# A change to a kernel

A Trainium2 kernel in raw Bass. Each change is traced through the code before it is run; then its result is given, and at the end why.

## The inputs

From the reference program:

~~~python
kernel_name = 'mk_seq_postln_d1_jaxref_r4_17ef04'
~~~

The reference program's inputs, by name, type and shape:

~~~text
L0_attn_x: float32 [32, 512, 256]
L0_attn_Wk: float32 [256, 256]
L0_attn_Wv: float32 [256, 256]
L0_attn_Wr: float32 [256, 256]
L0_attn_Wo: float32 [256, 256]
L0_attn_spatial_decay: float32 [256]
L0_attn_spatial_first: float32 [256]
L0_attn_mix_k: float32 [256]
L0_attn_mix_v: float32 [256]
L0_attn_mix_r: float32 [256]
L0_ffn_attention_mask: float32 [4, 1, 1024, 1024]
L0_ffn_position_ids: int32 [4, 1024]
L0_ffn_router_w: float32 [256, 1]
L0_ffn_router_b: float32 [1]
L0_ffn_wq: float32 [256, 256]
L0_ffn_wk: float32 [256, 256]
L0_ffn_wv: float32 [256, 256]
L0_ffn_wo: float32 [256, 256]
L0_ffn_w1: float32 [256, 1024]
L0_ffn_w2: float32 [1024, 256]
L0_ffn_ln1: float32 [256]
L0_ffn_ln2: float32 [256]
~~~

## The kernel

This version passes the check below. Parts that the changes do not touch are left out, as marked.

~~~python
import concourse.bass as bass
from concourse import mybir
from contextlib import ExitStack
import numpy as np
def rwkv_then_selected_block_kernel(nc, x_tok, x_chan, w_attn, columns, mask_rows, positions,
                                    router_w, router_b, w_qk, w_v, w_o, w_up, w_down,
                                    out):
    fp32 = mybir.dt.float32
    i32 = mybir.dt.int32
    u32 = mybir.dt.uint32
    ALU = mybir.AluOpType
    ACT = mybir.ActivationFunctionType
    AX = mybir.AxisListType
    P = 128
    B, T, C = x_tok.shape
    CC = C // P
    TJ = T // P
    HALF = C // 4
    EPS = 1e-5
    RING = 4
    DEN_EXP = 32
    LN2 = 0.6931471805599453
    K = T // 8
    KC = K - 1
    NP = B // 2
# ... lines 26 to 38 left out
    with ctx:
        def sb(name, shape, dt=fp32):
            return ctx.enter_context(nc.sbuf_tensor(name, shape, dt))
        def sem(name):
            return ctx.enter_context(nc.semaphore(name))
# ... lines 44 to 49 left out
        ident = sb("ident", [P, P])
        cols = sb("cols", [P, 4 * CC + 3])
        uw = cols[:, 0:2 * CC].rearrange("p (a c) -> p a c", c=CC)
        gains = cols[:, 2 * CC:4 * CC].rearrange("p (a c) -> p a c", c=CC)
# ... lines 54 to 56 left out
        rwb = sb("rwb", [P, C])
# ... lines 58 to 62 left out
        lnbias = sb("lnbias", [P, 2])
        MEAN, VAR, DOT, VE, VN, S1, S2 = range(7)
        stats_all = sb("stats_all", [P, B, TJ, 7])
        weights = sb("weights", [P, TJ * B])
        tokval = sb("tokval", [P, B, TJ, 2])
        ptok = sb("ptok", [P, MB, TJ], i32)
        ARENA = 34000
        arena = sb("arena", [P, ARENA])
        top = [0]
        def place(*shape):
            n = 1
            for s in shape:
                n *= s
            a = arena[:, top[0]:top[0] + n]
            top[0] += n
            assert top[0] <= ARENA, top[0]
            if len(shape) == 2:
                a = a.rearrange("p (a b) -> p a b", b=shape[1])
            elif len(shape) == 3:
                a = a.rearrange("p (a b c) -> p a b c", b=shape[1], c=shape[2])
            return a
        def both(*shape):
            return [place(*shape), place(*shape)]
# ... lines 86 to 92 stand in the diff
        ab = both(2 * CC, T)
        aa = [x[:, 0:CC, :] for x in ab]
        bb = [x[:, CC:2 * CC, :] for x in ab]
        ld = both(CC, T)
        gg = both(CC, T)
        junk = place(TJ, C)
        diff = place(T)
        st6 = both(TJ, 6)
        stat = both(TJ, 7)
        nm = both(TJ)
        ps = ctx.enter_context(nc.psum_tensor("ps", [P, 8, 512], fp32))
        psK, psR, psV = ps[:, 0:2, :], ps[:, 2:4, :], ps[:, 4:6, :]
        psY = ps[:, 6:8, :].rearrange("p a (j c) -> p (a j) c", c=C)
        wseq = [sb("wseq0", [B, T]), sb("wseq1", [B, T])]
        topv = sb("topv", [B, K])
        topi = sb("topi", [B, K], u32)
        topf = sb("topf", [B, K])
        ones = sb("ones", [B, P])
        slots4 = sb("slots4", [B, 4, K])
        bcol = sb("bcol", [P, 3])
        bcol_i = sb("bcol_i", [P, 1], i32)
        sel = sb("sel", [P, 4, NP])
        row_i = sb("row_i", [P, NP], i32)
        msk_i = sb("msk_i", [P, NP], i32)
        slotval = sb("slotval", [P, NP, 2])
# ... lines 118 to 120 left out
        trg = sb("trg", [P, 2, NP, HD // 2])
        blk = sb("blk", [P, P // HD])
        bm = sb("bm", [P, 2])
# ... lines 124 to 130 stand in the diff
        xsel = place(NP, C)
        x1 = place(NP, C)
        mall = place(NP, K)
        after_mall = top[0]
        ib = place(NP, 2 * K)
        oh = place(NP, TJ, P)
        mrow = [place(T) for _ in range(RING)]
# ... lines 138 to 146 stand in the diff
        rtmp = place(2 * C)
        qT = both(CC, P)
        kblk = [place(CC, 2 * P) for _ in range(2)]
        sc = place(H, K)
        mx = both(H)
        pT = both(H // 2, P)
# ... lines 153 to 169 stand in the diff
        edges_zero = sem("edges_zero")
        ident_made = sem("ident_made")
        consts_made = sem("consts_made")
# ... lines 173 to 194 left out
        y_added = sem("y_added")
# ... lines 196 to 203 left out
        values_kept = sem("values_kept")
# ... lines 205 to 225 left out
        x_made = sem("x_made")
# ... lines 227 to 232 left out
        mall_done = sem("mall_done")
# ... lines 234 to 240 left out
        rope_done = sem("rope_done")
# ... lines 242 to 254 left out
        o_done = sem("o_done")
        o_turned = sem("o_turned")
        oT_done = sem("oT_done")
# ... lines 258 to 263 stand in the diff
        h2T_done = sem("h2T_done")
        up_ready = sem("up_ready")
        gelu_done = sem("gelu_done")
# ... lines 267 to 270 left out
        fbn_done = sem("fbn_done")
        fag_done = sem("fag_done")
        fvar_done = sem("fvar_done")
# ... lines 274 to 280 stand in the diff
        out_v = out.rearrange("b (p j) c -> b p j c", j=TJ)
        out_rows = out.rearrange("b t c -> (b t) c")
        def rstd_of(tile, at):
            return tile[:, at.n:at.n + 1] if isinstance(at.n, int) else tile[:, bass.ts(at.n, 1)]
# ... lines 285 to 292 stand in the diff
            for k in range(RING):
                period(At(0, k))
            with eng.Fori(1, B // RING) as i:
                for k in range(RING):
                    period(At(i, k))
            for k in range(DEPTH):
                period(At(B // RING, k))
        class At:
            def __init__(self, i, k, ring=RING):
                self.i, self.k, self.ring = i + k // ring, k % ring, ring
                self.n = self.i * ring + self.k
                self.par, self.turn = self.k % 2, self.i * (ring // 2) + self.k // 2
            def back(self, d):
                return At(self.i, self.k - d, self.ring)
            def exists(self):
                return not isinstance(self.n, int) or 0 <= self.n < B
            def below(self, count):
                return not isinstance(self.n, int) or self.n < count
            def is_pair(self, back):
                return not isinstance(self.n, int) or 0 <= self.n - back < NP
            def had(self, d):
                return not isinstance(self.n, int) or self.n >= d
        def pairs(eng, period):
            for k in range(RING):
                period(At(0, k))
# ... lines 318 to 324 stand in the diff
                step(At(0, k, 2))
            with eng.Fori(1, count // 2 - 1) as i:
                for k in range(2):
# ... lines 328 to 330 left out
        def ahead(eng, period):
            for k in range(RING):
                period(At(0, k))
            with eng.Fori(1, NP // RING - 1) as i:
# ... lines 335 to 338 left out
        def plain(eng, step):
            for k in range(RING):
                step(At(0, k))
            with eng.Fori(1, NP // RING) as i:
                for k in range(RING):
                    step(At(i, k))
        @block.sync
        def _(sp):
            sp.dma_start(cols[:, :], columns).then_inc(small_in, 16)
            sp.dma_start(rwb[:, :], router_w.rearrange("(a c) -> a c", a=1).to_broadcast([P, C])).then_inc(small_in, 16)
            sp.dma_start(ptok[:, :, :], positions.rearrange("(b t) a -> b (t a)", b=MB)[:, 0:T].rearrange("b (p j) -> p b j", j=TJ)).then_inc(pos_in, 16)
            sp.dma_start(rbb[:, :], router_b.rearrange("(a c) -> a c", a=1).to_broadcast([P, 1])).then_inc(small_in, 16)
            def load_channels(s):
                if s.had(RING):
                    sp.wait_ge(r_ready, s.n - (RING - 1))
                else:
                    sp.wait_ge(edges_zero, 2 * RING)
                sp.dma_start(xs[s.k][0:HALF, 1:T], x_chan[s.n, 0:HALF, 0:T - 1]).then_inc(chan_in[s.k], 16)
# ... lines 357 to 370 stand in the diff
            for k in range(RING):
                period(At(0, k))
            for dst, src in ((wqk, w_qk), (wv, w_v), (wo, w_o), (wup, w_up), (wdn, w_down)):
                sp.dma_start(dst[:, :, :], src.rearrange("(c p) o -> p c o", p=P)).then_inc(w2_in, 16)
# ... lines 375 to 381 stand in the diff
            g = nc.gpsimd
            g.memset(ident[:, :], 0.0).then_inc(ident_made, 1)
            pool.wait_ge(ident_made, 1)
            g.affine_select(out=ident[:, :], in_=ident[:, :], compare_op=ALU.not_equal, fill=1.0,
# ... lines 386 to 389 left out
            g.memset(lnbias[:, 0:1], -DEN_EXP * LN2).then_inc(consts_made, 1)
            g.memset(lnbias[:, 1:2], 1e-6).then_inc(consts_made, 1)
# ... lines 392 to 403 left out
            def wait_apart(semaphore, value):
                pool.wait_ge(semaphore, value)
                if not isinstance(value, int):
                    g.tensor_tensor(tick[:, :], mhalf[:, 0:1], phalf[:, 0:1], ALU.add)
# ... lines 408 to 421 left out
            def log_sum_of(s):
                pool.wait_ge(ls_done, s.n + 1)
                g.tensor_tensor(ld[s.par][:, :, :], ld[s.par][:, :, :], er[s.par][:, :, :], ALU.add).then_inc(sum_done, 1)
            def scale_of(s):
# ... lines 426 to 428 left out
                g.tensor_tensor(stat[s.par][:, :, S1:S2 + 1], stat[s.par][:, :, VE:VN + 1], mhalf[:, 0:2 * TJ].rearrange("p (j a) -> p j a", a=2), ALU.pow).then_inc(s2_done, 1)
            differences_of(At(0, 0))
            mixes_of(At(0, 0))
            def period(at):
                nxt = at.back(-1)
                if nxt.exists():
                    differences_of(nxt)
                if nxt.exists():
                    mixes_of(nxt)
                if at.had(1) and at.back(1).exists():
                    log_sum_of(at.back(1))
                if at.had(3) and at.back(3).exists():
# ... lines 441 to 443 left out
            with pool.Fori(1, B // RING - 1) as i:
                for k in range(RING):
                    period(At(i, k))
            for k in range(RING + DEPTH):
                period(At(B // RING - 1, k))
            def store_group(n):
                pool.wait_ge(outr_done, n + 1)
                for q in range(GP * n, GP * (n + 1)):
                    g.indirect_dma_start(out_rows, bass.IndirectOffsetOnAxis(ap=row_i[:, q:q + 1], axis=0),
                                         outr[:, q, :], None).then_inc(scattered, 16)
# ... lines 454 to 467 stand in the diff
                if g_ >= 1:
                    store_group(g_ - 1)
            store_group(NG - 1)
            pool.wait_ge(scattered, 16 * NP)
        @block.tensor
        def _(pe):
            mm = nc.tensor.matmul
            def projections(s):
                pe.wait_ge(mixed, s.n + 1)
                for m, ps, ready, used in ((0, psK, k_ready, ek_done), (1, psV, v_ready, ekv_done), (2, psR, r_ready, er_done)):
                    if s.had(1):
                        pe.wait_ge(used, s.n)
                    for o in range(CC):
                        for c in range(CC):
                            rhs = xm[s.par][:, m, :] if c == 0 else xc[s.k][:, c, :]
                            last = mm(ps[:, o, :], wa[:, m, c, o * P:(o + 1) * P], rhs, start=(c == 0), stop=(c == CC - 1))
                    last.then_inc(ready, 1)
            def outputs(s):
                pe.wait_ge(g_ready, s.n + 1)
                if s.had(1):
                    pe.wait_ge(y_added, s.n)
                for j in range(TJ):
                    for c in range(CC):
                        last = mm(psY[:, j, :], gg[s.par][:, c, j * P:(j + 1) * P], wa[:, 3, c, :], start=(c == 0), stop=(c == CC - 1))
                last.then_inc(y_ready, 1)
            def period(at):
                if at.exists():
                    projections(at)
                if at.had(2) and at.back(2).exists():
# ... lines 497 to 502 left out
            pe.wait_ge(y_added, B)
            for j in range(TJ):
                last = nc.tensor.transpose(ps[0:B, 7, j * P:(j + 1) * P], weights[:, j * B:(j + 1) * B], ident[:, :])
            last.then_inc(w_turned, 1)
            def slots_turn(i):
                for h in range(2):
                    last = mm(ps[h * K:(h + 1) * K, 5 + i // 2, i * NP:(i + 1) * NP], slots4[:, i, :], ident[0:B, h:B:2], start=True, stop=True)
# ... lines 510 to 513 left out
            for i in range(4):
                pe.wait_ge(spread_made, i + 1)
                mm(ps[:, i, :], ones[:, :], spread[0:B, i, :], start=True, stop=True).then_inc(ib_ready, 1)
            pe.wait_ge(slots_ready, 1)
            slots_turn(2)
            slots_turn(3).then_inc(slots_turned, 1)
            def pick_values(at):
# ... lines 521 to 531 stand in the diff
                if at.had(2):
                    pe.wait_ge(mt_copied, at.n - 1)
                for j in range(TJ):
                    last = nc.tensor.transpose(ps[:, at.par, j * P:(j + 1) * P],
                                               mrow[at.k].rearrange("p (q j) -> p j q", j=TJ)[:, j, :], ident[:, :])
                last.then_inc(mt_turned, 1)
            def mask_pick(at):
                pe.wait_ge(mt_copied, at.n + 1)
                if at.had(2):
                    pe.wait_ge(mall_done, at.n - 1)
                for j in range(TJ):
                    last = mm(ps[:, 2 + at.par, 0:P], mrt[at.par][:, j, :], oh[:, at.n, j, :], start=(j == 0), stop=(j == TJ - 1))
# ... lines 544 to 548 left out
            def mask_period(at):
                if at.back(-1).below(NP):
# ... lines 551 to 553 left out
            def project_qk(at):
                pe.wait_ge(hnT_done, at.n + 1)
                if at.had(1):
                    pe.wait_ge(rope_done, at.n)
                for c in range(CC):
                    last = mm(ps[:, 7, :], hnT[at.par][:, c, :], wqk[:, c, :], start=(c == 0), stop=(c == CC - 1))
# ... lines 560 to 573 left out
            def o_turn(at):
                pe.wait_ge(o_done, at.n + 1)
                if at.had(1):
                    pe.wait_ge(x1_done, at.n)
# ... lines 578 to 580 left out
            def hn_turn(at):
# ... lines 582 to 585 left out
                for c in range(CC):
                    last = nc.tensor.transpose(ps[:, 5, c * P:(c + 1) * P], hn[at.par][:, c * P:(c + 1) * P], ident[:, :])
                last.then_inc(hn_turned, 1)
            def scores(at):
# ... lines 590 to 593 left out
                for b in range(2):
                    for c in range(CC):
                        for t in range(4):
                            rows = slice(32 * t, 32 * t + 32)
                            keys = kblk[at.par][rows, c, :].rearrange("p (h k) -> p h k", h=2)
                            last = mm(ps[b * K:(b + 1) * K, t, c * P:(c + 1) * P].rearrange("p (h k) -> p h k", h=2),
                                      qT[at.par][rows, c, b * K:(b + 1) * K], keys[:, :, b * K:(b + 1) * K], start=True, stop=True)
                last.then_inc(scores_ready, 1)
            def qk_turn(at, hn_before):
                pe.wait_ge(rope_done, at.n + 1)
                pe.wait_ge(hnT_done, hn_before)
                for c in range(4):
                    last = nc.tensor.transpose(ps[:, 5, c * P:(c + 1) * P], rq[at.par][:, c * P:(c + 1) * P], ident[:, :])
                last.then_inc(qk_turned, 1)
            def values(at, v_before):
                pe.wait_ge(pT_done, at.n + 1)
                pe.wait_ge(vblk_done, v_before)
                for b in range(2):
                    for hp in range(H // 2):
                        last = mm(ps[b * K:(b + 1) * K, 4, hp * 34:(hp + 1) * 34], pT[at.par][:, hp % 4 * CC + hp // 4, b * K:(b + 1) * K],
                                  vblk[at.k][:, b, hp * 34:(hp + 1) * 34], start=True, stop=True)
                last.then_inc(pv_ready, 1)
            def project_o(at):
                pe.wait_ge(oT_done, at.n + 1)
# ... lines 618 to 623 stand in the diff
                if at.is_pair(2):
                    p_turn(at.back(2))
                if at.below(NP):
                    project_v(at)
                if at.is_pair(3):
                    o_turn(at.back(3))
                if at.back(-1).below(NP):
                    hn_turn(at.back(-1))
                if at.is_pair(1):
# ... lines 633 to 653 stand in the diff
                    if g.had(1):
                        pe.wait_ge(gelu_done, FC // 2 * (g.n - 1) + k + 1)
                    for h in range(2):
                        f = 2 * k + h
                        for c in range(CC):
                            last = mm(ps[:, k, h * GP * P:(h + 1) * GP * P], wup[:, c, f * P:(f + 1) * P],
                                      h2T[:, c, bass.ts(g.n, GP * P)], start=(c == 0), stop=(c == CC - 1))
                    last.then_inc(up_ready, 1)
            def down(g):
# ... lines 663 to 665 left out
                for i in range(GP):
                    for f in range(FC):
                        last = mm(ps[:, 4 + g.par, i * C:(i + 1) * C], uT[g.par][:, f, i * P:(i + 1) * P], wdn[:, f, :],
                                  start=(f == 0), stop=(f == FC - 1))
                last.then_inc(dn_ready, 1)
            def mlp_period(g):
                if g.back(-1).below(NG):
# ... lines 673 to 676 left out
        @block.scalar
        def _(act):
# ... lines 679 to 681 left out
            a.activation(euw[:, :, :], uw, ACT.Exp, scale=1.0 / T).then_inc(eu_made, 1)
            act.wait_ge(consts_made, 5)
            def exp_k_of(s):
# ... lines 685 to 687 left out
                a.activation(ek[s.par][:, :, :], psK[:, :, :], ACT.Exp).then_inc(ek_done, 1)
            def exp_r_of(s):
# ... lines 690 to 692 left out
                a.activation(er[s.par][:, :, :], psR[:, :, :], ACT.Exp, scale=-1.0).then_inc(er_done, 1)
            def ln_den_of(s):
# ... lines 695 to 697 left out
                a.activation(ld[s.par][:, :, :], bb[s.par][:, :, :], ACT.Ln, scale=2.0 ** -DEN_EXP).then_inc(ld_done, 1)
            def ln_gate_of(s):
                act.wait_ge(clamp_done, s.n + 1)
                a.activation(er[s.par][:, :, :], er[s.par][:, :, :], ACT.Ln, bias=1.0).then_inc(ls_done, 1)
            def reciprocal_of(s):
                act.wait_ge(sum_done, s.n + 1)
                a.activation(ld[s.par][:, :, :], ld[s.par][:, :, :], ACT.Exp, scale=-1.0, bias=lnbias[:, 0:1]).then_inc(rec_done, 1)
# ... lines 705 to 715 stand in the diff
                if at.had(1) and at.back(1).exists():
                    reciprocal_of(at.back(1))
                if at.exists():
# ... lines 719 to 721 left out
                if at.had(3) and at.back(3).exists():
# ... lines 723 to 725 left out
            for i in range(4):
                act.wait_ge(ib_ready, i + 1)
                a.activation(ib[:, 4 * i:4 * i + 4, :].rearrange("p n k -> p (n k)"), ps[:, i, :], ACT.Copy).then_inc(ib_copied, 1)
# ... lines 729 to 731 left out
            def mask_copy(at):
# ... lines 733 to 735 left out
                a.activation(mrt[at.par].rearrange("p c k -> p (c k)"), ps[:, at.par, :], ACT.Copy).then_inc(mt_copied, 1)
            def square_of(at):
                act.wait_ge(x_made, at.n + 1)
                if at.had(2):
                    act.wait_ge(ssq_done, at.n - 1)
                a.activation(squares[at.par], xsel[:, at.n, :], ACT.Square, accum_out=rstd_of(ssq, at)).then_inc(ssq_done, 1)
# ... lines 742 to 744 left out
            plain(act, slot_period)
            act.wait_ge(ssq_done, NP)
            a.activation(rstd[:, :], ssq[:, :], ACT.Ln, scale=1.0 / C, bias=lnbias[:, 1:2]).then_inc(rstd_done, 1)
            act.wait_ge(rstd_done, 1)
            a.activation(rstd[:, :], rstd[:, :], ACT.Exp, scale=-0.5).then_inc(rstd_done, 1)
# ... lines 750 to 756 left out
            def v_copy(at):
# ... lines 758 to 760 left out
                for b in range(2):
                    for h in range(2):
                        dst = vblk[at.k][h * K:(h + 1) * K, b, :].rearrange("p (n d) -> p n d", d=34)[:, :, h * HD:(h + 1) * HD]
                        src = ps[b * K:(b + 1) * K, 4, 0:C].rearrange("p (n d) -> p n d", d=2 * HD)[:, :, h * HD:(h + 1) * HD]
                        last = a.activation(dst, src, ACT.Copy)
                last.then_inc(vblk_done, 1)
            def exp_p(at):
# ... lines 768 to 770 left out
                a.activation(pr[at.par][:, :, 0:KC], sc[:, :, 0:KC], ACT.Exp).then_inc(exp_done, 1)
            def q_copy(at):
# ... lines 773 to 775 left out
                a.activation(qT[at.par].rearrange("p c k -> p (c k)"), ps[:, 5, 0:CC * P], ACT.Copy).then_inc(qT_done, 1)
            def k_copy(at):
                for h in range(2):
                    last = a.activation(kblk[at.par][:, :, h * P:(h + 1) * P], ps[:, 5, CC * P:2 * CC * P].rearrange("p (c k) -> p c k", c=CC),
                                        ACT.Copy, scale=bm[:, h:h + 1])
                last.then_inc(kblk_done, 1)
            def pT_copy(at):
# ... lines 783 to 785 left out
                a.activation(pT[at.par].rearrange("p n k -> p (n k)"), ps[:, 0:2, :].rearrange("p b k -> p (b k)"), ACT.Copy).then_inc(pT_done, 1)
            def oT_copy(at):
                act.wait_ge(o_turned, at.n + 1)
# ... lines 789 to 795 stand in the diff
                    v_copy(at)
                if at.is_pair(3):
                    oT_copy(at.back(3))
                if at.back(-1).below(NP):
                    hnT_copy(at.back(-1))
# ... lines 801 to 823 stand in the diff
                for k in range(FC // 2):
                    act.wait_ge(up_ready, FC // 2 * g.n + k + 1)
                    a.activation(uT[g.par][:, 2 * k:2 * k + 2, :].rearrange("p f n -> p (f n)"), ps[:, k, :], ACT.Gelu_apprx_tanh).then_inc(gelu_done, 1)
            by_twos(act, NG, gelu_of)
        @block.vector
        def _(dve):
# ... lines 830 to 838 left out
            v.tensor_scalar(bcol[:, 1:2], bcol[:, 0:1], float(T), None, ALU.mult)
            v.tensor_scalar(bcol[:, 2:3], bcol[:, 0:1], float(MB - 1), 2048.0, ALU.min, ALU.mult)
            for j in range(TJ):
                v.tensor_scalar(tcol[:, j:j + 1], bcol[:, 0:1], float(TJ), float(j), ALU.mult, ALU.add)
            dve.wait_ge(pos_in, 16)
            v.tensor_copy(tokval[:, 0:MB, :, 1], ptok[:, :, :])
            v.tensor_copy(tokval[:, MB:B, :, 1], ptok[:, MB - 1, :].unsqueeze(1).to_broadcast([P, B - MB, TJ])).then_inc(b_made, 1)
# ... lines 846 to 848 left out
            v.reduce_sum(bm[:, :], blk[:, :].rearrange("p (n h) -> p h n", h=2), AX.X).then_inc(bm_made, 1)
            for c in range(CC):
                v.tensor_scalar(ewb[:, c, :], ewb[:, c, :], euw[:, 1, c:c + 1], None, ALU.mult).then_inc(ewb_made, 1)
            v.bn_stats(rwst[:, 0:6], rwb[:, :]).then_inc(rw_chain, 1)
# ... lines 853 to 855 left out
            v.tensor_scalar(rwb[:, :], rwb[:, :], rwst[:, 6:7], None, ALU.subtract).then_inc(rw_chain, 1)
            dve.wait_ge(rw_chain, 3)
            dve.wait_ge(ewb_made, 1 + CC)
            def recurrence_of(s):
# ... lines 860 to 862 left out
                v.tensor_tensor(ekv[:, :, :], ek[par][:, :, :], psV[:, :, :], ALU.mult).then_inc(ekv_done, 1)
# ... lines 864 to 867 left out
                for c in range(CC):
                    v.tensor_tensor_scan(bb[par][:, c, 1:T], ewb[:, c, 0:T - 1], ek[par][:, c, 0:T - 1], 0.0, ALU.mult, ALU.add)
                dve.wait_ge(ekv_done, s.n + 1)
                for c in range(CC):
                    last = v.tensor_tensor_scan(aa[par][:, c, 1:T], ewb[:, c, 0:T - 1], ekv[:, c, 0:T - 1], 0.0, ALU.mult, ALU.add)
                last.then_inc(scan_done, 1)
                dve.wait_ge(scan_done, s.n + 1)
                for c in range(CC):
                    last = v.scalar_tensor_tensor(bb[par][:, c, :], ek[par][:, c, :], euw[:, 0, c:c + 1], bb[par][:, c, :], ALU.mult, ALU.add)
                last.then_inc(den_done, 1)
                for c in range(CC):
                    last = v.scalar_tensor_tensor(aa[par][:, c, :], ekv[:, c, :], euw[:, 0, c:c + 1], aa[par][:, c, :], ALU.mult, ALU.add)
# ... lines 880 to 883 left out
            def gate_of(s):
# ... lines 885 to 889 left out
                for c in range(CC):
                    last = v.tensor_tensor(gg[par][:, c, :].rearrange("p (j q) -> p q j", j=TJ),
                                           aa[par][:, c, :].rearrange("p (q j) -> p q j", j=TJ),
                                           ld[par][:, c, :].rearrange("p (q j) -> p q j", j=TJ), ALU.mult)
                last.then_inc(g_ready, 1)
# ... lines 895 to 910 stand in the diff
                last.then_inc(aggr_done, 1)
                dve.wait_ge(aggr_done, s.n + 1)
                v.tensor_scalar(stat[par][:, :, VE], stat[par][:, :, VAR], EPS, None, ALU.add)
                v.tensor_scalar(stat[par][:, :, VN], stat[par][:, :, VAR], 1.0 + EPS / 4, EPS * EPS / 4, ALU.mult, ALU.add).then_inc(t2_done, 1)
            def shift_of(s):
                dve.wait_ge(s2_done, s.n + 1)
                v.scalar_tensor_tensor(nm[s.par][:, :], stat[s.par][:, :, MEAN], -1.0, stat[s.par][:, :, S2], ALU.mult, ALU.mult).then_inc(nm_done, 1)
                v.tensor_copy(stats_all[:, s.n, :, :], stat[s.par][:, :, :]).then_inc(stats_kept, 1)
            def period(at):
                if at.exists():
                    recurrence_of(at)
                if at.exists():
                    clamp_of(at)
                if at.had(1) and at.back(1).exists():
                    gate_of(at.back(1))
                if at.had(3) and at.back(3).exists():
                    shift_of(at.back(3))
                if at.had(2) and at.back(2).exists():
# ... lines 929 to 931 left out
            def link(ins):
                n_chain[0] += 1
                ins.then_inc(dve_chain, 1)
                dve.wait_ge(dve_chain, n_chain[0])
            dve.wait_ge(stats_kept, B)
            link(v.tensor_tensor(weights[:, :].rearrange("p (j b) -> p b j", j=TJ), stats_all[:, :, :, DOT], stats_all[:, :, :, S1], ALU.mult))
            v.tensor_scalar(weights[:, :], weights[:, :], rbb[:, 0:1], None, ALU.add).then_inc(w_ready, 1)
            link(v.tensor_tensor(tokval[:, :, :, 0], stats_all[:, :, :, VN], stats_all[:, :, :, S2], ALU.mult))
            link(v.tensor_tensor(tokval[:, :, :, 0], tokval[:, :, :, 0], stats_all[:, :, :, S1], ALU.mult))
            dve.wait_ge(w_turned, 1)
            link(v.tensor_copy(wseq[0][:, :].rearrange("b (p j) -> b j p", j=TJ), ps[0:B, 7, :].rearrange("b (j p) -> b j p", j=TJ)))
            for r in range(K // 8):
                eight = slice(8 * r, 8 * r + 8)
                link(v.max(topv[:, eight], wseq[r % 2][:, :]))
                link(v.max_index(topi[:, eight], topv[:, eight], wseq[r % 2][:, :]))
                if r < K // 8 - 1:
                    link(v.match_replace(wseq[1 - r % 2][:, :], topv[:, eight], wseq[r % 2][:, :], NEG))
            link(v.tensor_copy(topf[:, :], topi[:, :]))
            v.tensor_scalar(slots4[:, 0, :], topf[:, :], bcol[0:B, 1:2], None, ALU.add)
            v.tensor_scalar(slots4[:, 1, :], topf[:, :], 2.0, bcol[0:B, 2:3], ALU.mult, ALU.add).then_inc(idx_listed, 1)
            for i in range(4):
                v.tensor_tensor(spread[0:B, i, :].rearrange("b (n k) -> b n k", k=K), topf[:, :].unsqueeze(1).to_broadcast([B, B // 4, K]),
                                ident[0:B, i * B // 4:(i + 1) * B // 4].unsqueeze(2).to_broadcast([B, B // 4, K]), ALU.mult).then_inc(spread_made, 1)
            dve.wait_ge(idx_turned, 1)
            v.tensor_copy(row_i[:, :], ps[:, 5, 0:NP]).then_inc(idx_ready, 1)
            v.tensor_copy(msk_i[:, :], ps[:, 5, NP:2 * NP]).then_inc(idx_ready, 1)
            link(v.tensor_scalar(slots4[:, 3, :], topv[:, :], topv[:, K - 1:K], -1.0, ALU.is_gt, ALU.mult))
            v.tensor_scalar(slots4[:, 3, :], slots4[:, 3, :], 2.0, None, ALU.add)
            v.tensor_copy(slots4[:, 2, 0:KC], topv[:, 0:KC])
            v.memset(slots4[:, 2, KC:K], 0.0).then_inc(slots_ready, 1)
# ... lines 962 to 964 left out
            for par in range(2):
                v.memset(pr[par][:, :, KC:K], 0.0).then_inc(zeros_made, 1)
            dve.wait_ge(zeros_made, RING + 2)
            for k in range(RING):
                for h in range(2):
                    v.memset(vblk[k][h * K:(h + 1) * K, :, :].rearrange("p b (n d) -> p (b n) d", d=34)[:, :, 32 + h:33 + h], 1.0).then_inc(zeros_made, 1)
            dve.wait_ge(slots_turned, 1)
            v.tensor_copy(sel[:, 2:4, :].rearrange("p a n -> p (a n)"), ps[:, 6, 2 * NP:4 * NP]).then_inc(sel_made, 1)
            dve.wait_ge(sel_made, 1)
            def one_hot(at):
                v.tensor_tensor(oh[:, at.n, :, :], ib[:, at.n, :].unsqueeze(1).to_broadcast([P, TJ, P]),
# ... lines 976 to 984 stand in the diff
                if at.back(-2).below(NP):
                    one_hot(at.back(-2))
                keep_values(at)
# ... lines 988 to 993 left out
            dve.wait_ge(values_kept, NP)
            dve.wait_ge(inv_made, HD // 2)
            HF = HD // 2
            link(v.tensor_tensor(ang[:, :].rearrange("p (n d) -> p n d", d=HF), slotval[:, :, 1].unsqueeze(2).to_broadcast([P, NP, HF]),
                                 inv[:, :].unsqueeze(1).to_broadcast([P, NP, HF]), ALU.mult))
            v.tensor_scalar(trn[:, 0, :], ang[:, :], TWO_PI_INV, 0.25, ALU.mult, ALU.add)
            link(v.tensor_scalar(trn[:, 1, :], ang[:, :], TWO_PI_INV, None, ALU.mult))
            link(v.tensor_scalar(trn[:, :, :], trn[:, :, :], MAGIC, MAGIC, ALU.add, ALU.subtract))
            trf = trg[:, :, :, :].rearrange("p a n d -> p a (n d)")
            twice = ang[:, :].unsqueeze(1).to_broadcast([P, 2, NP * HF])
            link(v.scalar_tensor_tensor(trf, trn[:, :, :], -C1, twice, ALU.mult, ALU.add))
            link(v.scalar_tensor_tensor(trf, trn[:, :, :], -C2, trf, ALU.mult, ALU.add))
            link(v.scalar_tensor_tensor(trf, trn[:, :, :], -C3, trf, ALU.mult, ALU.add))
            link(v.tensor_scalar(trf[:, 0, :], trf[:, 0, :], HALF_PI, None, ALU.add))
            v.tensor_scalar(trn[:, :, :], trf, PI, -PI, ALU.min, ALU.max).then_inc(ang_ready, 1)
            def mask_keep(at):
                dve.wait_ge(mm_done, at.n + 1)
                for b in range(2):
                    block = slice(b * K, (b + 1) * K)
                    last = v.tensor_copy(mall[block, at.n, :], ps[block, 2 + at.par, block])
                last.then_inc(mall_done, 1)
# ... lines 1015 to 1018 left out
            plain(dve, slot_period)
            mask_keep(At(NP // RING, -1))
            dve.wait_ge(rstd_done, 2)
            dve.wait_ge(mall_done, NP)
            dve.wait_ge(sin_done, 1)
            def normed(at):
# ... lines 1025 to 1030 stand in the diff
                    dve.wait_ge(exp_done, at.n)
                mask = mall[:, at.n, :].unsqueeze(1).unsqueeze(1).to_broadcast([P, 4, 4, K])
                v.tensor_tensor(sc.rearrange("p (t h) k -> p t h k", t=4), ps[:, 0:4, 0:256].rearrange("p t (h k) -> p t h k", k=K),
                                mask, ALU.add).then_inc(s_done, 1)
                dve.wait_ge(s_done, at.n + 1)
                v.tensor_reduce(mx[at.par], sc[:, :, 0:KC], AX.X, ALU.max).then_inc(mx_done, 1)
                dve.wait_ge(mx_done, at.n + 1)
                v.tensor_tensor(sc[:, :, 0:KC], sc[:, :, 0:KC], mx[at.par].unsqueeze(2).to_broadcast([P, H, KC]),
                                ALU.subtract).then_inc(sub_done, 1)
            def rope(at):
# ... lines 1041 to 1046 left out
                cos = trg[:, 0, at.n, :].unsqueeze(1)
                sin = trg[:, 1, at.n, :].unsqueeze(1)
                v.tensor_tensor(dst, src, cos.unsqueeze(1).to_broadcast([P, 2 * H, 2, HF]), ALU.mult)
                for half in range(2):
                    last = v.tensor_tensor(tmp[:, :, half, :], src[:, :, 1 - half, :], sin.to_broadcast([P, 2 * H, HF]), ALU.mult)
                last.then_inc(rope_part, 1)
                dve.wait_ge(rope_part, at.n + 1)
                for half, op in ((0, ALU.subtract), (1, ALU.add)):
                    last = v.tensor_tensor(dst[:, :, half, :], dst[:, :, half, :], tmp[:, :, half, :], op)
                last.then_inc(rope_done, 1)
            def output_of(at):
# ... lines 1058 to 1063 left out
                v.tensor_tensor(osb[at.par].rearrange("p (n h d) -> p n h d", h=2, d=HD), o[:, :, 0:32].rearrange("p n (h d) -> p n h d", h=2),
                                rd[at.par].rearrange("p (n h) -> p n h", h=2).unsqueeze(3).to_broadcast([P, H // 2, 2, HD]),
                                ALU.mult).then_inc(o_done, 1)
            def residual(at):
                dve.wait_ge(wo_ready, at.n + 1)
                v.tensor_tensor(x1[:, at.n, :], ps[:, 6, 0:C], xsel[:, at.n, :], ALU.add).then_inc(x1_done, 1)
            def att_period(at):
                if at.below(NP):
# ... lines 1072 to 1077 stand in the diff
                    output_of(at.back(2))
                if at.is_pair(3):
                    residual(at.back(3))
# ... lines 1081 to 1096 stand in the diff
                v.tensor_tensor(x2g, ps[:, 4 + g.par, :].rearrange("p (i c) -> p i c", c=C), x1[:, pair0, :], ALU.add).then_inc(x2_read, 1)
                dve.wait_ge(x2_read, g.n + 1)
                v.tensor_tensor(x2g, x2g, sel[:, 2, pair0].unsqueeze(2).to_broadcast([P, GP, C]), ALU.mult).then_inc(x2_weighted, 1)
                dve.wait_ge(x2_weighted, g.n + 1)
                v.tensor_tensor(x2g, x2g, xshare[:, pair0, :], ALU.add).then_inc(x2_done, 1)
                dve.wait_ge(x2_done, g.n + 1)
                for i in range(GP):
                    last = v.bn_stats(f[:, i, 0:6], x2g[:, i, :])
# ... lines 1105 to 1111 left out
                v.tensor_scalar(f[:, :, 8], f[:, :, 7], EPS, None, ALU.add).then_inc(fvar_done, 1)
                dve.wait_ge(fpow_done, g.n + 1)
                for i in range(GP):
                    last = v.tensor_scalar(outr[:, pair_at(g, i), :].rearrange("p a c -> p (a c)"), x2g[:, i, :],
                                           f[:, i, 6:7], f[:, i, 9:10], ALU.subtract, ALU.mult)
# ... lines 1117 to 1147 left out
~~~

## The check

Each version is built for the chip and then run in the instruction-level simulator with its race detector on. The run must end, and the outputs must be finite and agree with the reference within bounds. A version can fail by a data race, a semaphore race, a deadlock, NaN or inf, wrong values, a read of memory that it has not written, or a refusal by the build. The simulator fills memory that was never written with NaN and refuses most reads of bytes that still belong to an earlier tile.

## Change 1, to the kernel above

~~~diff
--- before.py
+++ after.py
@@ -86,7 +86,7 @@
         xs = [place(T) for _ in range(4)]
         xc = [place(CC, T) for _ in range(4)]
         xm = both(3, T)
-        xt = both(TJ, C)
+        xt = [place(TJ, C) for _ in range(RING)]
         ek = both(CC, T)
         er = both(CC, T)
         ekv = place(CC, T)
@@ -124,7 +124,7 @@
         tcol = sb("tcol", [P, TJ])
         ssq = sb("ssq", [P, NP])
         rstd = sb("rstd", [P, NP])
-        rstd2 = sb("rstd2", [P, NP])
+        norm2 = [sb("norm2_0", [P, 3]), sb("norm2_1", [P, 3])]
         fst = sb("fst", [P, 2, GP, 10])
         dtick = sb("dtick", [P, 1])
         top[0] = 0
@@ -138,9 +138,16 @@
         mrt = both(TJ, P)
         squares = both(C)
         spread = place(4, 512)
+        assert top[0] <= ARENA - 4224
+        top[0] = ARENA - 4224
         pr = both(H, K)
         vblk = [place(2, H // 2 * 34) for _ in range(RING)]
         top[0] = after_mall
+        h2T = place(CC, NP * P)
+        hn2 = both(C)
+        squares2 = both(C)
+        xshare = place(NP, C)
+        after_shares = top[0]
         hn = both(C)
         hnT = both(CC, P)
         rq = both(2 * C)
@@ -153,17 +160,14 @@
         rd = both(H)
         osb = both(C)
         oT = both(CC, P)
-        top[0] = after_mall
-        h2T = place(CC, NP * P)
+        assert top[0] <= ARENA - 4224
+        top[0] = after_shares
         uT = both(FC, GP * P)
-        hn2 = both(C)
         x2 = both(GP, C)
         outr = place(NP, C)
-        sq2 = outr
-        xshare = place(NP, C)
         chan_in = [sem(f"chan_in{p}") for p in range(4)]
-        tok_in = [sem(f"tok_in{p}") for p in range(2)]
-        row_out = [sem(f"row_out{p}") for p in range(2)]
+        tok_in = [sem(f"tok_in{p}") for p in range(4)]
+        row_out = [sem(f"row_out{p}") for p in range(4)]
         w_in = sem("w_in")
         w2_in = sem("w2_in")
         small_in = sem("small_in")
@@ -258,6 +262,7 @@
         wo_ready = sem("wo_ready")
         x1_done = sem("x1_done")
         ssq2_done = sem("ssq2_done")
+        ln2_done = sem("ln2_done")
         rstd2_done = sem("rstd2_done")
         hn2_made = sem("hn2_made")
         hn2_turned = sem("hn2_turned")
@@ -274,7 +279,8 @@
         fpow_done = sem("fpow_done")
         outr_done = sem("outr_done")
         scattered = sem("scattered")
-        rows_in = [sem(f"rows_in{k}") for k in range(RING)]
+        rows_in = sem("rows_in")
+        shares_made = sem("shares_made")
         mrow_in = [sem(f"mrow_in{k}") for k in range(4)]
         chan_v = x_chan.rearrange("b (c p) t -> b p c t", p=P)
         tok_v = x_tok.rearrange("b (p j) c -> b p j c", j=TJ)
@@ -285,8 +291,8 @@
         def pair_at(g, i):
             return slice(GP * g.n + i, GP * g.n + i + 1) if isinstance(g.n, int) else bass.ds(g.n * GP + i, 1)
         def first_part_over(eng):
-            for par in range(2):
-                eng.wait_ge(row_out[par], 16 * (B // 2))
+            for k in range(RING):
+                eng.wait_ge(row_out[k], 16 * (B // RING))
         block = ctx.enter_context(nc.Block())
         DEPTH = 3
         def periods(eng, period):
@@ -318,7 +324,7 @@
             with eng.Fori(1, NP // RING - 1) as i:
                 for k in range(RING):
                     period(At(i, k))
-            for k in range(RING + 3):
+            for k in range(RING + 4):
                 period(At(NP // RING - 1, k))
         def by_twos(eng, count, step):
             for k in range(2):
@@ -357,14 +363,14 @@
                 sp.dma_start(xs[s.k][HALF:P, 0:T - 1], x_chan[s.n, HALF:P, 1:T]).then_inc(chan_in[s.k], 16)
                 sp.dma_start(xc[s.k][:, :, :], chan_v[s.n]).then_inc(chan_in[s.k], 16)
             def load_tokens(s):
-                if s.had(2):
-                    sp.wait_ge(row_out[s.par], 16 * s.turn)
-                sp.dma_start(xt[s.par][:, :, :], tok_v[s.n]).then_inc(tok_in[s.par], 16)
+                if s.had(RING):
+                    sp.wait_ge(row_out[s.k], 16 * s.i)
+                sp.dma_start(xt[s.k][:, :, :], tok_v[s.n]).then_inc(tok_in[s.k], 16)
             def period(at):
                 if at.back(-2).exists():
                     load_channels(at.back(-2))
-                if at.had(1):
-                    load_tokens(at.back(1))
+                if at.exists():
+                    load_tokens(at)
             load_channels(At(0, 0))
             sp.dma_start(wa[:, :, :, :], w_attn.rearrange("m (c p) o -> p m c o", p=P)).then_inc(w_in, 16)
             load_channels(At(0, 1))
@@ -375,7 +381,7 @@
             with sp.Fori(1, B // RING - 1) as i:
                 for k in range(RING):
                     period(At(i, k))
-            for k in range(RING + 1):
+            for k in range(RING):
                 period(At(B // RING - 1, k))
         @block.gpsimd
         def _(pool):
@@ -454,14 +460,16 @@
             pool.wait_ge(idx_ready, 2)
             first_part_over(pool)
             for q in range(NP):
-                if q >= RING:
-                    pool.wait_ge(x_made, q - RING + 1)
                 g.indirect_dma_start(xsel[:, q, :], None, out_rows,
-                                     bass.IndirectOffsetOnAxis(ap=row_i[:, q:q + 1], axis=0)).then_inc(rows_in[q % RING], 16)
+                                     bass.IndirectOffsetOnAxis(ap=row_i[:, q:q + 1], axis=0)).then_inc(rows_in, 16)
+            for q in range(NP):
                 if q >= RING:
                     pool.wait_ge(mt_turned, q - RING + 1)
                 g.indirect_dma_start(mrow[q % RING], None, mask_rows,
                                      bass.IndirectOffsetOnAxis(ap=msk_i[:, q:q + 1], axis=0)).then_inc(mrow_in[q % RING], 16)
+            pool.wait_ge(x_made, NP)
+            pool.wait_ge(mall_done, NP)
+            g.tensor_tensor(xshare, xsel, sel[:, 3, :].unsqueeze(2).to_broadcast([P, NP, C]), ALU.mult).then_inc(shares_made, 1)
             for g_ in range(NG):
                 pool.wait_ge(fvar_done, g_ + 1)
                 g.tensor_tensor(fst[:, g_ % 2, :, 9], fst[:, g_ % 2, :, 8], mhalf[:, 0:GP], ALU.pow).then_inc(fpow_done, 1)
@@ -521,11 +529,9 @@
                 pe.wait_ge(oh_made, at.n + 1)
                 if at.had(2):
                     pe.wait_ge(values_kept, at.n - 1)
-                for b in range(2):
-                    for j in range(TJ):
-                        seq = 2 * at.n + b
-                        last = mm(ps[b * K:(b + 1) * K, 6 + at.par, 0:2], oh[:, at.n, j, b * K:(b + 1) * K], tokval[:, seq, j, :],
-                                  start=(j == 0), stop=(j == TJ - 1))
+                for j in range(TJ):
+                    last = mm(ps[:, 6 + at.par, 0:4], oh[:, at.n, j, :], tokval[:, 2 * at.n:2 * at.n + 2, j, :],
+                              start=(j == 0), stop=(j == TJ - 1))
                 last.then_inc(values_picked, 1)
             def mask_turn(at):
                 pe.wait_ge(mrow_in[at.k], 16 * (at.i + 1))
@@ -618,6 +624,12 @@
                 for c in range(CC):
                     last = mm(ps[:, 6, 0:C], oT[at.par][:, c, :], wo[:, c, :], start=(c == 0), stop=(c == CC - 1))
                 last.then_inc(wo_ready, 1)
+            def hn2_turn(at, q_before):
+                pe.wait_ge(hn2_made, at.n + 1)
+                pe.wait_ge(rope_done, q_before)
+                for c in range(CC):
+                    last = nc.tensor.transpose(ps[:, 7, c * P:(c + 1) * P], hn2[at.par][:, c * P:(c + 1) * P], ident[:, :])
+                last.then_inc(hn2_turned, 1)
             def att_period(at):
                 if at.below(NP):
                     project_qk(at)
@@ -633,21 +645,17 @@
                     scores(at.back(1))
                 if at.below(NP):
                     qk_turn(at, at.n + 2 if at.back(-1).below(NP) else NP)
+                if at.is_pair(4):
+                    hn2_turn(at.back(4), at.n + 1 if at.below(NP) else NP)
                 if at.is_pair(2):
                     values(at.back(2), at.n + 1 if at.below(NP) else NP)
+                if at.is_pair(4):
+                    pe.wait_ge(h2T_done, at.back(4).n + 1)
                 if at.is_pair(3):
                     project_o(at.back(3))
             pe.wait_ge(w2_in, 5 * 16)
             hn_turn(At(0, 0))
             pairs(pe, att_period)
-            def hn2_turn(at):
-                pe.wait_ge(hn2_made, at.n + 1)
-                if at.had(2):
-                    pe.wait_ge(h2T_done, at.n - 1)
-                for c in range(CC):
-                    last = nc.tensor.transpose(ps[:, 6 + at.par, c * P:(c + 1) * P], hn2[at.par][:, c * P:(c + 1) * P], ident[:, :])
-                last.then_inc(hn2_turned, 1)
-            plain(pe, hn2_turn)
             def up(g):
                 pe.wait_ge(h2T_done, GP * (g.n + 1))
                 for k in range(FC // 2):
@@ -705,11 +713,11 @@
             def rows_of(s):
                 act.wait_ge(nm_done, s.n + 1)
                 for j in range(TJ):
-                    last = a.activation(xt[s.par][:, j, :], xt[s.par][:, j, :], ACT.Identity,
+                    last = a.activation(xt[s.k][:, j, :], xt[s.k][:, j, :], ACT.Identity,
                                         scale=stat[s.par][:, j, S2:S2 + 1], bias=nm[s.par][:, j:j + 1])
                 last.then_inc(rows_done, 1)
                 act.wait_ge(rows_done, s.n + 1)
-                act.dma_start(out_v[s.n], xt[s.par][:, :, :]).then_inc(row_out[s.par], 16)
+                act.dma_start(out_v[s.n], xt[s.k][:, :, :]).then_inc(row_out[s.k], 16)
             def period(at):
                 if at.exists():
                     exp_k_of(at)
@@ -789,7 +797,21 @@
                 if at.had(2):
                     act.wait_ge(wo_ready, at.n - 1)
                 a.activation(oT[at.par].rearrange("p c k -> p (c k)"), ps[:, 6, 0:C], ACT.Copy).then_inc(oT_done, 1)
+            def norm2_of(at):
+                act.wait_ge(x1_done, at.n + 1)
+                a.activation(squares2[at.par], x1[:, at.n, :], ACT.Square, accum_out=norm2[at.par][:, 0:1]).then_inc(ssq2_done, 1)
+                act.wait_ge(ssq2_done, at.n + 1)
+                a.activation(norm2[at.par][:, 1:2], norm2[at.par][:, 0:1], ACT.Ln, scale=1.0 / C, bias=lnbias[:, 1:2]).then_inc(ln2_done, 1)
+                act.wait_ge(ln2_done, at.n + 1)
+                a.activation(norm2[at.par][:, 2:3], norm2[at.par][:, 1:2], ACT.Exp, scale=-0.5).then_inc(rstd2_done, 1)
+            def h2T_copy(at):
+                act.wait_ge(hn2_turned, at.n + 1)
+                for c in range(CC):
+                    last = a.activation(h2T[:, c, bass.ts(at.n, P)], ps[:, 7, c * P:(c + 1) * P], ACT.Copy, scale=gains[:, 1, c:c + 1])
+                last.then_inc(h2T_done, 1)
             def att_period(at):
+                if at.is_pair(4):
+                    norm2_of(at.back(4))
                 if at.is_pair(2):
                     pT_copy(at.back(2))
                 if at.below(NP):
@@ -801,23 +823,15 @@
                 if at.below(NP):
                     q_copy(at)
                     k_copy(at)
+                if at.is_pair(4):
+                    h2T_copy(at.back(4))
                 if at.is_pair(1):
                     exp_p(at.back(1))
             hnT_copy(At(0, 0))
             act.wait_ge(bm_made, 1)
             act.wait_ge(zeros_made, 3 * RING + 2)
             pairs(act, att_period)
-            act.wait_ge(ssq2_done, 1)
-            a.activation(rstd2[:, :], ssq[:, :], ACT.Ln, scale=1.0 / C, bias=lnbias[:, 1:2]).then_inc(rstd2_done, 1)
-            act.wait_ge(rstd2_done, 1)
-            a.activation(rstd2[:, :], rstd2[:, :], ACT.Exp, scale=-0.5).then_inc(rstd2_done, 1)
             a.preload_act_table(ACT.Gelu_apprx_tanh)
-            def h2T_copy(at):
-                act.wait_ge(hn2_turned, at.n + 1)
-                for c in range(CC):
-                    last = a.activation(h2T[:, c, bass.ts(at.n, P)], ps[:, 6 + at.par, c * P:(c + 1) * P], ACT.Copy, scale=gains[:, 1, c:c + 1])
-                last.then_inc(h2T_done, 1)
-            plain(act, h2T_copy)
             def gelu_of(g):
                 if g.had(2):
                     act.wait_ge(dn_ready, g.n - 1)
@@ -895,16 +909,16 @@
             def statistics_of(s):
                 par = s.par
                 dve.wait_ge(y_ready, s.n + 1)
-                dve.wait_ge(tok_in[par], 16 * (s.turn + 1))
-                v.tensor_tensor(xt[par][:, :, :], psY[:, :, :], xt[par][:, :, :], ALU.add).then_inc(y_added, 1)
+                dve.wait_ge(tok_in[s.k], 16 * (s.i + 1))
+                v.tensor_tensor(xt[s.k][:, :, :], psY[:, :, :], xt[s.k][:, :, :], ALU.add).then_inc(y_added, 1)
                 dve.wait_ge(y_added, s.n + 1)
                 for j in range(TJ):
-                    last = v.bn_stats(st6[par][:, j, :], xt[par][:, j, :])
+                    last = v.bn_stats(st6[par][:, j, :], xt[s.k][:, j, :])
                 last.then_inc(bn_done, 1)
                 for j in range(TJ):
                     if j == TJ - 1:
                         dve.wait_ge(bn_done, s.n + 1)
-                    v.tensor_tensor_reduce(junk[:, j, :], xt[par][:, j, :], rwb[:, :], 1.0, 0.0, ALU.mult, ALU.add,
+                    v.tensor_tensor_reduce(junk[:, j, :], xt[s.k][:, j, :], rwb[:, :], 1.0, 0.0, ALU.mult, ALU.add,
                                            stat[par][:, j, 2:3])
                 for j in range(TJ):
                     last = v.bn_aggr(stat[par][:, j, 0:2], st6[par][:, j, :])
@@ -976,9 +990,12 @@
                                 tcol[:, :].unsqueeze(2).to_broadcast([P, TJ, P]), ALU.is_equal).then_inc(oh_made, 1)
             def keep_values(at):
                 dve.wait_ge(values_picked, at.n + 1)
-                v.tensor_copy(slotval[:, at.n, :], ps[:, 6 + at.par, 0:2]).then_inc(values_kept, 1)
+                for b in range(2):
+                    block = slice(b * K, (b + 1) * K)
+                    last = v.tensor_copy(slotval[block, at.n, :], ps[block, 6 + at.par, 2 * b:2 * b + 2])
+                last.then_inc(values_kept, 1)
             def x_of(at):
-                dve.wait_ge(rows_in[at.k], 16 * (at.i + 1))
+                dve.wait_ge(rows_in, 16 * NP)
                 dve.wait_ge(values_kept, at.n + 1)
                 v.tensor_scalar(xsel[:, at.n, :], xsel[:, at.n, :], slotval[:, at.n, 0:1], None, ALU.mult).then_inc(x_made, 1)
             def pick_period(at):
@@ -1025,6 +1042,9 @@
                 if at.had(2):
                     dve.wait_ge(hn_turned, at.n - 1)
                 v.tensor_scalar(hn[at.par], xsel[:, at.n, :], rstd_of(rstd, at), None, ALU.mult).then_inc(hn_made, 1)
+            def normed2(at):
+                dve.wait_ge(rstd2_done, at.n + 1)
+                v.tensor_scalar(hn2[at.par], x1[:, at.n, :], norm2[at.par][:, 2:3], None, ALU.mult).then_inc(hn2_made, 1)
             def softmax_in(at):
                 dve.wait_ge(scores_ready, at.n + 1)
                 if at.had(1):
@@ -1072,6 +1092,8 @@
                     rope(at)
                 if at.back(-2).below(NP):
                     normed(at.back(-2))
+                if at.is_pair(4):
+                    normed2(at.back(4))
                 if at.is_pair(1):
                     softmax_in(at.back(1))
                 if at.is_pair(2):
@@ -1081,16 +1103,8 @@
             normed(At(0, 0))
             normed(At(0, 1))
             pairs(dve, att_period)
+            dve.wait_ge(shares_made, 1)
             dve.wait_ge(x1_done, NP)
-            link(v.tensor_tensor(sq2, x1, x1, ALU.mult))
-            v.tensor_tensor(xshare, xsel, sel[:, 3, :].unsqueeze(2).to_broadcast([P, NP, C]), ALU.mult)
-            v.reduce_sum(ssq[:, :], sq2, AX.X).then_inc(ssq2_done, 1)
-            dve.wait_ge(rstd2_done, 2)
-            def normed2(at):
-                if at.had(2):
-                    dve.wait_ge(hn2_turned, at.n - 1)
-                v.tensor_scalar(hn2[at.par], x1[:, at.n, :], rstd_of(rstd2, at), None, ALU.mult).then_inc(hn2_made, 1)
-            plain(dve, normed2)
             def finish(g):
                 x2g, f, pair0 = x2[g.par], fst[:, g.par, :, :], bass.ts(g.n, GP)
                 dve.wait_ge(dn_ready, g.n + 1)
~~~

### Trace

1. Hunks in order.
- `xt` becomes four buffers.
- `rstd2` gives way to `norm2` pairs.
- The second arena layout moves: `pr`/`vblk` go to the end, and `h2T`, `hn2`, `squares2`, `xshare` sit before `hn`. `uT`, `x2`, `outr` start at `after_shares`.
- `tok_in` and `row_out` become four each, `ln2_done` and `shares_made` are new, and `rows_in` is one semaphore.
- `first_part_over` waits on four semaphores, and the `pairs` tail runs RING + 4.
- SP token loads lose their lag.
- Pool gathers all `xsel` rows first, then masks, then computes `xshare`.
- `pick_values` becomes four 128-column matmuls into `0:4` of bank 6/7.
- The second norm, its transpose (bank 7) and `h2T_copy` move into `att_period`.
- `rows_of`, `statistics_of`, `keep_values`, `x_of` and `normed2` follow suit.

2. Sizes. The code implies K = 64, T = 512, TJ = 4, C = 256, CC = 2, B = 32, NP = 16, H = 16, GP = 2, FC = 8. First layout in floats: xs 2048, xc 4096, xm 3072, xt 4096, ek 2048, er 2048, ekv 1024, ab 4096, ld 2048, gg 2048, junk 1024, diff 512, small 112. The sum is 28272 of 34000.

3. Second layout. `after_mall` = 9216. ib ends at 11264, oh 19456, mrow 21504, mrt 22528, squares 23040, spread 25088, below 29776. pr takes 2048 and vblk 2176, together 4224, ending exactly at 34000. Then h2T ends at 13312, hn2 13824, squares2 14336, xshare 18432. hn through oT end at 26688, below 29776. uT ends at 22528, x2 23552, outr 27648. Both asserts hold. SBUF outside the arena barely changes, and semaphores grow by about three.

4. Does a moved buffer meet a live one? New xt spans 9216–13312, so `xt[2]` and `xt[3]` now lie under `oh` (11264–19456), while an output DMA may still read them. Old xt was 9216–11264, exactly `ib`, which ACT writes first. The ACT lines before the ib copies are left out. `one_hot` reads ib, so it follows the ib copies; a row_out wait guarding those through `first_part_over` now covers all four at 16·8. The printed lines show no gap. `spread` (23040–25088) lies over ld and gg, whose last readers precede `y_ready`, and DVE has passed `stats_kept` B. pr and vblk overlap nothing beyond 28272.

5. Is `xshare` written over live `oh`? Pool waits `x_made` 16 and `mall_done` 16; the latter follows every `mask_pick`, the last reader of oh. Those waits also order the `xsel` scaling, and `sel` was copied earlier on DVE. It is an SBUF-only tensor_tensor, legal on GpSimd. DVE waits `shares_made` before `finish`. Closed.

6. Attention buffers over phase-two ones: hn, hnT, rq, qT, kblk, sc, pT lie over oh, mrow, mrt, squares, spread. DVE starts after `mall_done` 16 and `rstd_done` 2, and the other engines' first writes follow `normed`. The `rstd_done` wait covers ACT's writes into squares. uT lies over hn..kblk, and PE's `up` follows all its reads of them. x2 lies over sc, and its write follows `dn_ready`, later than `exp_p`. outr lies over pT, osb and oT, whose PE reads also precede.

7. Token ring. Load n = 5 (i = 1, k = 1) waits `row_out[1]` ≥ 16, the store of row 1. DVE waits `tok_in[1]` ≥ 32. Load 31 (i = 7) waits `row_out[3]` ≥ 112. Only one DMA per semaphore is in flight, because store n+4 needs load n+4. SP's last trips give n = 28..31, so all 32 loads are issued. Each total is 128, which matches `16 * (B // RING)`.

8. Gathers. Sixteen DMAs share `rows_in`, and the only wait is 256. The Trainium skill on DMA warns that intermediate values are ambiguous; the full total is not. Mask gather 4 waits `mt_turned` 1, which needs only mask 0. No cycle.

9. `pick_values`. Output row m gets four numbers: both sequences' two values. Rows 0–63 take columns 0:2 and rows 64–127 take 2:4, as `keep_values` copies with partition starts 0 and 64. Each sequence's values are finite, so unwanted products are harmless. Start on j = 0 covers one group alone in its bank. `values_kept` increments after the second copy. The moving operand is [P,2,2] and the output [P,4], equal counts of four. The slice `2 * at.n:2 * at.n + 2` may have a loop value in it; elsewhere `bass.ds` or `ts` is preferred. Nothing printed forbids either, but this is the least sure build point.

10. Pair schedule. The tail gives n = 12..19, so `is_pair(4)` covers pairs 8..15; Fori trips n = 4..11 cover 0..7. All 16 are done. Trip n = 4: ACT `norm2_of(0)` waits `x1_done` 1, produced by DVE `residual(0)` in period 3, from PE `project_o(0)` in period 3. DVE `normed2(0)` waits `rstd2_done` 1; PE `hn2_turn(0)` waits `hn2_made` 1 and `rope_done` 5. ACT `h2T_copy(0)` comes after q and k copies, which need `qk_turn(4)`, earlier on PE. PE then waits `h2T_done` 1 and does `project_o(1)`. ACT reaches `exp_p(3)` afterwards, and its DVE input `softmax_in(3)` needs scores, issued earlier on PE. No cycle; n = 19 repeats it with `rope_done` 16.

11. Bank 7. `project_qk(4)` writes it, rope reads it, `hn2_turn` waits `rope_done` 5, ACT reads it, and PE waits `h2T_done` before `project_qk(5)`. No collision. For the MLP, banks 0–3 were last read before `exp_done` 16 and `pT_done` 16, both waited by PE; bank 4's reader precedes `o_done` 16.

12. Removed waits. Does `hn2[par]` for pair m overwrite what `hn2_turn(m-2)` reads? `rstd2_done` m+1 comes from ACT after `h2T_copy(m-1)`, which waited `hn2_turned` m. Closed. `norm2[par]` is rewritten after `x1_done` m+1, incremented by DVE after `normed2(m-1)`. Its three ACT steps have waits between them, and both small columns are written before being read. The scale and 1e-6 bias match the first norm.

13. Weighing. No ordering, space or value fault was found. The riskiest new access is `oh` over `xt[2]`/`xt[3]`, closed as far as printed by the four-way `first_part_over` ahead of ib. After it comes the `tokval` slice at build. The forecast is a pass.

Verdict before the run: it passes the check (chance of passing: 77 in 100).

### Result

The version passed the check.

## Why change 1 passed

A near version failed with a data race:

~~~text
RaceCondition: Single-core race (core 0)
READ(norm2_0) without proper synchronization with prior op WRITE(norm2_0) which is Activation instruction #407, but this READ is only synchronized with Activation instructions through #406.
Prior Instruction I-2961 : ACT Activation wait:S[ln2_done]>=R[Activation_tmp_2946] out=[dt.float32@norm2_0_set+2:[[3, 128], [1, 1]]] in=[dt.float32@norm2_0_set+1:[[3, 128], [1, 1]], 0, -0.5, 0] func=ActivationFunctionType.Exp  update:S[rstd2_done]++1
[cut]
~~~

From that version to this one:

~~~diff
--- before.py
+++ after.py
@@ -805,5 +805,4 @@
                 act.wait_ge(ln2_done, at.n + 1)
                 a.activation(norm2[at.par][:, 2:3], norm2[at.par][:, 1:2], ACT.Exp, scale=-0.5).then_inc(rstd2_done, 1)
-                a.activation(hn2[at.par], x1[:, at.n, :], ACT.Copy, scale=norm2[at.par][:, 2:3]).then_inc(hn2_made, 1)
             def h2T_copy(at):
                 act.wait_ge(hn2_turned, at.n + 1)
@@ -1044,4 +1043,7 @@
                     dve.wait_ge(hn_turned, at.n - 1)
                 v.tensor_scalar(hn[at.par], xsel[:, at.n, :], rstd_of(rstd, at), None, ALU.mult).then_inc(hn_made, 1)
+            def normed2(at):
+                dve.wait_ge(rstd2_done, at.n + 1)
+                v.tensor_scalar(hn2[at.par], x1[:, at.n, :], norm2[at.par][:, 2:3], None, ALU.mult).then_inc(hn2_made, 1)
             def softmax_in(at):
                 dve.wait_ge(scores_ready, at.n + 1)
@@ -1091,4 +1093,6 @@
                 if at.back(-2).below(NP):
                     normed(at.back(-2))
+                if at.is_pair(4):
+                    normed2(at.back(4))
                 if at.is_pair(1):
                     softmax_in(at.back(1))
~~~

The rule is that a ScalarE read of bytes that ScalarE has just written needs a semaphore wait or an explicit drain; issue order on the ScalarE queue is not enough. The message shows it. The Trainium skill's VectorE page supports it, having measured on trn2 a ScalarE accumulator output read stale as the next op's `scale`.

The place most easily broken is the third column of `norm2[at.par]`. ACT writes it with the `ACT.Exp` that does `.then_inc(rstd2_done, 1)`. In this version the only reader is DVE's `normed2`, which first executes `dve.wait_ge(rstd2_done, at.n + 1)`. Inside `norm2_of`, the waits on `ssq2_done` and `ln2_done` order the two earlier columns. The `x1` read is also ordered: `rstd2_done` follows ACT's wait on `x1_done`.

The near version read that column on ACT directly after the `Exp`, in `a.activation(hn2[at.par], x1[:, at.n, :], ACT.Copy, scale=norm2[at.par][:, 2:3])`, with no wait on `rstd2_done`. Its message names the prior write I-2961, the `Exp` at `norm2_0_set+2`, as instruction #407, and says the READ is synchronized only through #406. The reader is not named; it is likely that `Copy`, and #406 likely the `Ln`, whose `ln2_done` was the last wait. Whether this exact pair reads stale data on a chip was not run.

The trace in hindsight. The forecast was right. Step 10 decided it: "DVE `normed2(0)` waits `rstd2_done` 1" is the line the near version lacked. Step 12 adds that the "three ACT steps have waits between them" and covers buffer reuse.

The layout sums, 28272 and 26688, and the semaphore values recount correctly.

Step 4 rests on the left-out ACT lines before the `ib` copies. Step 11 rests on left-out lines of `rope` and the P transposes. The pass settles step 9's build doubt about the `tokval` slice, and step 4's overlap as far as the simulator checks. Step 13 ranked that overlap riskiest and did not name the `norm2` column.

To carry over. When a statistic is moved into a per-pair ScalarE chain and then used as a `scale` or scalar operand, check that its reader comes behind a wait or an explicit drain that covers the instruction that wrote that very column, even if both run on one engine.
